# Paged-cache attention layer with rotary embedding and output projection

A Trainium2 kernel in raw Bass, and a series of changes to it. Each change is traced through the code, then its result is given.

A first phase walks one shared list, `tasks`, on every engine: it forms the rows `x0`, projects them into q, k and v in 96 units, normalises and rotates q and k, and stores fp16 high and low parts to DRAM beside the re-staged cache pages. A second phase loops over 32 sequences: the sync engine loads keys and queries, the pool engine gathers values, and the tensor engine scores, transposes and weighs, while the scalar and vector engines do the exponentials, splits and normalisation. The last phase transposes `wo` in eight blocks of four heads through three `wo_nat` slots, multiplies it with the stored attention tiles and adds `x0`. Buffers rotate over one to eight slots, and explicit semaphores order every hand-over between engines and DMAs.

## The inputs

The reference program's inputs, by name, type and shape:

~~~text
x: float32 [32, 32, 512]
itok_B_0_30: int32 [32]
itok_Bx16_0_63: int32 [32, 16]
itok_B_207_1644: int32 [32]
L0_cond_weights: float32 [32, 32, 32]
L1_cond_Wq: float32 [4096, 512]
L1_cond_Wk: float32 [1024, 512]
L1_cond_Wv: float32 [1024, 512]
L1_cond_Wo: float32 [512, 4096]
L1_cond_q_norm_w: float32 [128]
L1_cond_k_norm_w: float32 [128]
L1_cond_k_cache: float32 [64, 32, 8, 128]
L1_cond_v_cache: float32 [64, 32, 8, 128]
~~~

## The kernel

This version passes the check below. Parts that the changes do not touch are left out, as marked.

~~~python
from contextlib import ExitStack
import numpy as np
import concourse.bass as bass
from concourse import mybir
F32 = mybir.dt.float32
F32R = mybir.dt.float32r
F16 = mybir.dt.float16
I32 = mybir.dt.int32
ALU = mybir.AluOpType
ACT = mybir.ActivationFunctionType
SP_ENGINE = mybir.EngineType.SP
AX_X = mybir.AxisListType.X
P = 128
B, SEQ, HID = 32, 32, 512
D, HQ, HK = 128, 32, 8
REP = HQ // HK
PAGES, PSIZE, NPP = 64, 32, 16
L = NPP * PSIZE
KEYS = L + SEQ
SUBJECTS = 32
EPS = 1e-6
SCALE = 1.0 / float(np.sqrt(D))
MASKED = 1e30
HALF_D = D // 2
GB = P // SEQ
NG = B // GB
KC = HID // P
CH = 512
HPC = CH // D
SCALE_BITS = 14
P_SCALE = 2.0**SCALE_BITS
FLOOR_QK, FLOOR_V = 1e-12, 1e-25
BIGGEST = 1e38
SPLIT = 2 * PSIZE
BLK = HPC * SPLIT
NHALF = HK // HPC
NCH = L // P
TWO_PI = 2.0 * np.pi
# ... lines 39 to 41 left out
ROUND_MAGIC = 1.5 * 2.0**23
PI_BELOW = 3.1415925
def words(tile):
    return tile[:].bitcast(F32)
def build(nc, x, seq_idx, table, seqlens, l0_w, wq, wk, wv, wo, qw, kw, k_cache, v_cache,
          ident_d, key_pos_d, inv_freq_d, tok_pos_d, block_mask_d, out):
    persist = ExitStack()
    NKCH = PAGES // GB
    ROWS2 = 2 * P
    NWV = HK * D // ROWS2
    NSCAN = 2 * NKCH + NWV
    NSUM = NSCAN + NG
    NTOP = 4
    QS, KS, VS = 0, 1, 2
    def allocate(stack):
        def sb(name, shape, dt=F32):
            return stack.enter_context(nc.sbuf_tensor(name, shape, dt))
        def psum(name, shape):
            return stack.enter_context(nc.psum_tensor(name, shape, F32))
        return sb, psum
    def sem(name):
        return persist.enter_context(nc.semaphore(name))
    k_pages_t = nc.dram_tensor("k_pages_t", (PAGES, D, NHALF * BLK), F16).ap()
    k_new_t = nc.dram_tensor("k_new_t", (B, D, NHALF * BLK), F16).ap()
    q_t = nc.dram_tensor("q_t", (B, D, HK * BLK), F16).ap()
    v_pages = nc.dram_tensor("v_pages", (PAGES * PSIZE, HK * 2 * D), F16).ap()
    v_new = nc.dram_tensor("v_new", (B, SEQ, HK, 2 * D), F16).ap()
    o_t = nc.dram_tensor("o_t", (B, NHALF, D, HPC * P), F32).ap()
# ... lines 70 to 117 left out
    NCN = 3
# ... lines 119 to 129 left out
    NPJ = 3
# ... lines 131 to 139 left out
    NST = 6
# ... lines 141 to 153 left out
    NPR = 2 * HPC
# ... lines 155 to 158 left out
    NPT = 3
# ... lines 160 to 165 left out
    NTB, NOB = 3, 1
# ... lines 167 to 178 left out
    WOH, NWO = 4, 3
    LAST = HQ // WOH - 1
# ... lines 181 to 186 left out
    NWB = 6
# ... lines 188 to 208 left out
    d_qt = [sem(f"d_qt{i}") for i in range(2)]
    d_vs = [sem(f"d_vs{i}") for i in range(2)]
    d_vn = [sem(f"d_vn{i}") for i in range(2)]
    d_ost = [sem(f"d_ost{i}") for i in range(2)]
    t_qk, v_max, a_exp = sem("t_qk"), sem("v_max"), sem("a_exp")
    v_mask, p_zero = sem("v_mask"), sem("p_zero")
    t_t, a_thi, v_tlo = sem("t_t"), sem("a_thi"), sem("v_tlo")
    t_tn, a_tnhi, v_tnlo = sem("t_tn"), sem("a_tnhi"), sem("v_tnlo")
    t_pv, t_pvn = sem("t_pv"), sem("t_pvn")
    v_rec, v_on, t_to, a_ost = sem("v_rec"), sem("v_on"), sem("t_to"), sem("a_ost")
    d_wo = [sem(f"d_wo{i}") for i in range(NWO)]
    d_of = [sem(f"d_of{i}") for i in range(2)]
    d_out = [sem(f"d_out{i}") for i in range(2)]
    t_w, a_whi, v_wlo = sem("t_w"), sem("a_whi"), sem("v_wlo")
    a_oshi, v_oslo, t_y, v_res = sem("a_oshi"), sem("v_oslo"), sem("t_y"), sem("v_res")
    chunks = [("q", wq, c) for c in range(HK)] + [("k", wk, 0), ("k", wk, 1), ("v", wv, 0), ("v", wv, 1)]
    units = [(c, g) for c in range(len(chunks)) for g in range(NG)]
    NU = len(units)
    NN = NG * (HK + NHALF)
    passes = ([("scan", n) for n in range(NSCAN)] + [("k", n) for n in range(NKCH)]
              + [("v", n) for n in range(NKCH)])
    pass_no = {t: n for n, t in enumerate(passes)}
    tasks = [("tr", "w", 0, kc) for kc in range(KC)]
    for g in range(NG + 1):
        if g < NG:
            tasks.append(("l0", g))
        if g >= 1:
            tasks.append(("tr", "x", g - 1, 0))
    PER_UNIT = {u: [] for u in range(NU)}
    for n in range(NSCAN):
        PER_UNIT[2 + n].append(("scan", n))
    TOPS0 = 3 + NSCAN
    for n, t in enumerate((("tops",), ("top_row",), ("scales",))):
        PER_UNIT[TOPS0 + 2 * n].append(t)
    for h in range(2):
        PER_UNIT[TOPS0 + 6 + 2 * h].append(("k_table", h))
    K0 = TOPS0 + 7
    V0, V1 = 70, NU - 3
    for n in range(NKCH * NHALF):
        PER_UNIT[K0 + n * (V0 - K0) // (NKCH * NHALF)].append(("tr", "k", n // NHALF, n % NHALF))
    for n in range(NKCH):
        PER_UNIT[V0 + n * (V1 - V0) // NKCH].append(("vc", n))
    PREFETCH = NU - 10
    for u in range(NU):
        early = [("norm", u - 1)] if 1 <= u <= NN else []
        late = [("normed", t[1]) for t in early]
        if 2 <= u <= NN + 1:
            late.append(("add", u - 2))
        if 3 <= u <= NN + 2:
            late.append(("post", u - 3))
        tasks += early
        if u >= NN:
            tasks += late
        tasks.append(("proj", u))
        c, g = units[u]
        if c + 1 < len(chunks) and g % 2 == 0:
            tasks.append(("tr", "w", c + 1, g // 2))
        tasks += [t for t in PER_UNIT[u] if t[0] == "tr"]
        if u < NN:
            tasks.append(("root", u))
            tasks += late
        tasks += [t for t in PER_UNIT[u] if t[0] != "tr"]
    jobs = [t for t in tasks if t[0] == "tr"]
    job_no = {t[1:]: n for n, t in enumerate(jobs)}
    NHB = B * NHALF
    NP2 = B * HK
    STEPS = NP2 + 2
    def at(i, place):
        n, rest = divmod(i - place, HPC)
        return n if rest == 0 and 0 <= n < NHB else None
    TO, TN, WN, ON = HPC + 1, 2, 3, HPC
    tjobs = []
    for i in range(STEPS):
        if i < NP2:
            tjobs.append(("t", i))
        if at(i, TO) is not None:
            tjobs.append(("to", at(i, TO)))
        if at(i, TN) is not None:
            tjobs.append(("tn", at(i, TN)))
    tjob_no = {t: n for n, t in enumerate(tjobs)}
    def at_pair(i):
        return (0, L - SEQ)[i % 2]
    def at_old(i):
        return (0, L)[i % 2]
    def at_new(i):
        return (L, L - SEQ)[i % 2]
    def probs_of(i):
        return probs[:, (i % NPR) // 2, (i % 2) * KEYS:(i % 2 + 1) * KEYS]
    def evacuated(eng, n):
        if n < 0:
            return
        kind, i = tjobs[n]
        if kind == "t":
            eng.wait_ge(v_tlo, i + 1)
        elif kind == "tn":
            eng.wait_ge(v_tnlo, i + 1)
        else:
            eng.wait_ge(a_ost, i + 1)
    def all_stored(eng):
        for i in range(NST):
            eng.wait_ge(d_st[i], 16 * (NU // NST))
        for i in range(2):
            eng.wait_ge(d_cst[i], 16 * NKCH)
    def add_residual(dve, g):
        dve.wait_ge(t_y, NHALF * (g + 1))
        if g >= 2:
            dve.wait_ge(d_out[g % 2], 16 * (g // 2))
        dve.tensor_tensor(result[g % 2][:], ps_y[g % 2][:], x0[:, g, :], ALU.add).then_inc(v_res, 1)
    def k_staged(ch):
        return c_stage[ch % 2][:].rearrange("p (a h s f) -> p a h s f", a=GB, h=NHALF, s=2)
    def v_staged(ch):
        return c_stage[ch % 2][:].rearrange("p (j s d) -> p j s d", j=HK, s=2)
    OS_AT = (WOH, WOH * LAST - 1)
    HEADS = HQ // NHALF
    def by_head(tile):
        return tile[:].rearrange("p b (h t) -> p h b t", t=SEQ)
    with persist, nc.Block() as block:
        @block.sync
        def _(sp):
            def load_x(h):
                tiles = slice(h * NG // 2, (h + 1) * NG // 2)
                sp.dma_start(x0[:, tiles, :], x.rearrange("(g a) c t -> (a c) g t", a=GB)[:, tiles, :]).then_inc(d_x, 16)
            for dst, src in ((subj_all, seq_idx), (seq_all, seqlens)):
                sp.dma_start(dst[:], src.rearrange("(a b) -> a b", a=1).to_broadcast((P, B))).then_inc(d_tok, 16)
            sp.dma_start(tok_pos[:], tok_pos_d).then_inc(d_tok, 16)
            sp.dma_start(inv_freq[:], inv_freq_d.to_broadcast((P, HALF_D))).then_inc(d_tok, 16)
            load_x(0)
            sp.dma_start(block_mask[:], block_mask_d).then_inc(d_const, 16)
            sp.dma_start(ident[:], ident_d).then_inc(d_const, 16)
            sp.dma_start(norm_q[:], qw.rearrange("(a d) -> a d", a=1).to_broadcast((P, D))).then_inc(d_const, 16)
            sp.dma_start(norm_k[:], kw.rearrange("(a d) -> a d", a=1).to_broadcast((P, D))).then_inc(d_const, 16)
            sp.dma_start(table_all[:], table.rearrange("(a b) n -> a (b n)", a=1).to_broadcast((P, B * NPP))
                         ).then_inc(d_const, 16)
            def load_w(c):
                _, w, k = chunks[c]
                if c >= 2:
                    sp.wait_ge(t_tr, job_no[("w", c - 2, KC - 1)] + 1)
                sp.dma_start(w_nat[c % 2][:], w[k * CH:(k + 1) * CH, :].rearrange("(j p) h -> p j h", p=P)
                             ).then_inc(d_w[c % 2], 16)
            def load_c(n):
                what, ch = passes[n]
                if what == "scan" and ch >= 2 * NKCH:
                    r0 = ROWS2 * (ch - 2 * NKCH)
                    src = wv[r0:r0 + ROWS2, :].rearrange("(p a) h -> p (a h)", a=2)
                else:
                    cache = v_cache if what == "v" or what == "scan" and ch >= NKCH else k_cache
                    ch %= NKCH
                    src = cache[GB * ch:GB * (ch + 1)].rearrange("a t h d -> (a t) (h d)")
                sp.dma_start(c_nat[n % NCN][:], src).then_inc(d_c[n % NCN], 16)
            def load_keys(b):
                s = b % 2
                if b >= 2:
                    sp.wait_ge(t_qk, HK * (b - 1))
                sp.dma_start(qt[s][:].rearrange("p j f -> p (j f)"), q_t[b]).then_inc(d_qt[s], 16)
                sp.dma_start(kt[s][:, NPP, :], k_new_t[b]).then_inc(d_kt[s], 16)
                _, pages = nc.values_load_multi_w_load_instructions(
                    page_ids[0:1, b * NPP:(b + 1) * NPP], engines=[SP_ENGINE], min_val=0, max_val=PAGES - 1,
                    skip_runtime_bounds_check_because="page_ids is clamped to the pages on the vector engine")
                for pg, page in enumerate(pages):
                    sp.dma_start(kt[s][:, pg, :], k_pages_t[bass.ds(page, 1)].rearrange("a d f -> (a d) f")
                                 ).then_inc(d_kt[s], 16)
            def load_new_v(b):
                s = b % 2
                if b >= 2:
                    sp.wait_ge(t_pvn, NHALF * (b - 1))
                for j in range(4):
                    sp.dma_start(vn[s][SEQ * j:SEQ * (j + 1), :, j % 2],
                                 v_new[b].rearrange("t (m j) f -> j t m f", j=2)[j % 2]).then_inc(d_vn[s], 16)
# ... lines 377 to 383 left out
            for t in tasks:
                if t == ("proj", PREFETCH):
                    for i in range(NST):
                        sp.wait_ge(d_st[i], 16 * len(range(i, NN, NST)))
                    for i in range(2):
                        sp.wait_ge(d_cst[i], 16 * NKCH // 2)
                    sp.wait_ge(v_rope, 4)
                    sp.wait_ge(v_vrow, 1)
                    load_keys(0)
                if t[:2] == ("tr", "k") and t[3] == NHALF - 1:
# ... lines 394 to 398 left out
                    load_c(pass_no["k", ch] + NCN)
                if t[0] == "vc":
                    ch = t[1]
                    sp.wait_ge(v_vclo, ch + 1)
                    sp.dma_start(v_pages[P * ch:P * (ch + 1)], c_stage[ch % 2][:]).then_inc(d_cst[ch % 2], 16)
                    if ch + NCN < NKCH:
                        load_c(pass_no["v", ch] + NCN)
                if t[0] == "scan":
                    sp.wait_ge(a_scan, t[1] + 1)
                    load_c(t[1] + NCN)
                if t[0] == "proj":
                    c, g = units[t[1]]
                    if g == 0 and c + 2 < len(chunks):
                        load_w(c + 2)
                if t[0] == "proj" and t[1] >= NN:
                    u = t[1]
                    c, g = units[u]
                    sp.wait_ge(v_proj, u + 1)
                    k = HPC * chunks[c][2]
                    sp.dma_start(v_new[GB * g:GB * (g + 1), :, k:k + HPC].rearrange("b t j f -> (b t) (j f)"),
                                 stage[u % NST][:]).then_inc(d_st[u % NST], 16)
                if t[0] == "post":
                    u = t[1]
                    c, g = units[u]
                    kind, _, k = chunks[c]
                    sp.wait_ge(v_rtlo, u + 1)
                    dst = (q_t if kind == "q" else k_new_t)[GB * g:GB * (g + 1), :, k * BLK:(k + 1) * BLK]
                    sp.dma_start(dst.rearrange("b d f -> d b f"), stage[u % NST][:].rearrange("p (b f) -> p b f", b=GB)
                                 ).then_inc(d_st[u % NST], 16)
            def load_wo(k):
                if k >= NWO:
                    sp.wait_ge(t_w, WOH * (k - NWO + 1))
                sp.dma_start(wo_nat[k % NWO][:],
                             wo[:, k * WOH * D:(k + 1) * WOH * D].rearrange("(j p) f -> p j f", p=P)
                             ).then_inc(d_wo[k % NWO], 16)
            def store_o(n):
                sp.wait_ge(a_ost, n + 1)
                sp.dma_start(o_t[n // NHALF, n % NHALF], o_stage[n % 2][:]).then_inc(d_ost[n % 2], 16)
            all_stored(sp)
            sp.wait_ge(p_zero, 4)
            load_new_v(0)
            sp.wait_ge(d_vs[0], 16 * NCH)
            for b in range(B):
                if b + 1 < B:
                    load_keys(b + 1)
                    load_new_v(b + 1)
                if 0 <= b - (B - 2 - NWO) < NWO:
                    load_wo(b - (B - 2 - NWO))
                if b >= 1:
                    store_o(2 * b - 2)
                    store_o(2 * b - 1)
            store_o(NHB - 2)
            store_o(NHB - 1)
            for i in range(2):
                sp.wait_ge(d_ost[i], 16 * NHB // 2)
            def load_of(m):
                g, h = divmod(m, NHALF)
                if m >= 2:
                    sp.wait_ge(v_oslo, m - 1)
                sp.dma_start(of[m % 2][:], o_t[GB * g:GB * (g + 1), h].rearrange("b d f -> d b f")
                             ).then_inc(d_of[m % 2], 16)
            load_of(0)
            load_of(1)
            for k in range(NWO, HQ // WOH):
                load_wo(k)
            for m in range(NG * NHALF):
                if m >= 2:
                    load_of(m)
                if m % NHALF == 1 and m // NHALF >= 1:
                    g = m // NHALF - 1
                    sp.wait_ge(v_res, g + 1)
                    sp.dma_start(out[GB * g:GB * (g + 1)].rearrange("b s t -> (b s) t"), result[g % 2][:]
                                 ).then_inc(d_out[g % 2], 16)
            g = NG - 1
            sp.wait_ge(v_res, g + 1)
            sp.dma_start(out[GB * g:GB * (g + 1)].rearrange("b s t -> (b s) t"), result[g % 2][:]
                         ).then_inc(d_out[g % 2], 16)
            for i in range(2):
                sp.wait_ge(d_out[i], 16 * NG // 2)
        @block.gpsimd
        def _(pool):
            pool.wait_ge(v_rows, GB)
            for g in range(NG):
                pool.indirect_dma_start(w_gath[:, g, :], None, l0_w.rearrange("s c d -> (s c) d"),
                                        bass.IndirectOffsetOnAxis(ap=w_rows[:, g:g + 1], axis=0)
                                        ).then_inc(d_gath, 16)
            for i in range(2):
                pool.memset(mask[i][:], 0.0).then_inc(p_zero, 1)
                pool.memset(vn[i][:], 0.0).then_inc(p_zero, 1)
            for t in tasks:
                if t[0] != "normed":
                    continue
                u = t[1]
                c, g = units[u]
                kind = chunks[c][0]
                pool.wait_ge(v_rope, 2 if kind == "q" else 4)
                pool.wait_ge(v_proj, u + 1)
                if u >= 2:
                    pool.wait_ge(v_roped, u - 1)
                s = u % 2
                a_tab = rope_a[kind][:, g:g + 1, :].to_broadcast((P, HPC, D))
                pool.tensor_tensor(rot_a[s][:], normed[s][:], a_tab, ALU.mult)
                for h in range(2):
                    b_tab = rope_b[kind][:, g:g + 1, h * HALF_D:(h + 1) * HALF_D].to_broadcast((P, HPC, HALF_D))
                    last = pool.tensor_tensor(rot_b[s][:, :, h * HALF_D:(h + 1) * HALF_D],
                                              normed[s][:, :, (1 - h) * HALF_D:(2 - h) * HALF_D], b_tab, ALU.mult)
                last.then_inc(p_rot, 1)
            def load_v(b):
                if b >= 2:
                    pool.wait_ge(t_pv, HK * (b - 1))
                for c in range(NCH):
                    pool.indirect_dma_start(vs[b % 2][:, c].rearrange("p j s d -> p (j s d)"), None, v_pages,
                                            bass.IndirectOffsetOnAxis(
                                                ap=v_row[:, b * NCH + c:b * NCH + c + 1], axis=0)
                                            ).then_inc(d_vs[b % 2], 16)
            for i in range(2):
                pool.wait_ge(d_cst[i], 16 * NKCH)
            pool.wait_ge(t_proj, NU)
            load_v(0)
            pool.wait_ge(d_kt[1], 16 * (NPP + 1))
            for b in range(B):
                if b + 1 < B:
                    load_v(b + 1)
        @block.scalar
        def _(act):
            act.wait_ge(v_ang, 1)
            act.activation(sin_t[:], red_a[:], ACT.Sin)
            act.activation(cos_t[:], red_b[:], ACT.Sin).then_inc(a_sin, 1)
            act.wait_ge(d_const, 16 * 5)
            for i, w in enumerate((norm_q, norm_k)):
                act.activation(squares[i][:, 0, :], w[:], ACT.Abs, accum_out=norm_sums[:, i:i + 1]).then_inc(a_nsum, 1)
            for t in tasks:
                if t[0] == "tr":
                    n = job_no[t[1:]]
                    act.wait_ge(t_tr, n + 1)
                    src = ps_tr[n % 2][:]
                    if t[1] == "x":
                        act.activation(squares[t[2] % 2][:].rearrange("p h d -> p (h d)"), x0[:, t[2], :], ACT.Abs,
                                       accum_out=abs_sums[:, NSCAN + t[2]:NSCAN + t[2] + 1]).then_inc(a_xsum, 1)
                        act.activation(x0t_hi[:, :, t[2] * P:(t[2] + 1) * P],
                                       src.rearrange("p (k t) -> p k t", k=KC), ACT.Copy).then_inc(a_trhi, 1)
# ... lines 540 to 549 left out
                elif t[0] == "scan":
                    n = t[1]
                    act.wait_ge(d_c[n % NCN], 16 * (n // NCN + 1))
                    act.activation(c_nat[n % NCN][:], c_nat[n % NCN][:], ACT.Abs,
                                   accum_out=abs_sums[:, n:n + 1]).then_inc(a_scan, 1)
                elif t[0] == "vc":
                    ch = t[1]
                    n = pass_no["v", ch]
                    act.wait_ge(d_c[n % NCN], 16 * (n // NCN + 1))
                    act.wait_ge(d_cst[ch % 2], 16 * ((NKCH + ch) // 2))
                    act.activation(v_staged(ch)[:, :, 0, :], c_nat[n % NCN][:].rearrange("p (j d) -> p j d", j=HK),
                                   ACT.Copy, scale=scale[:, VS:VS + 1]).then_inc(a_vchi, 1)
                elif t[0] == "proj":
# ... lines 563 to 569 left out
                    else:
                        if u == 0:
                            act.wait_ge(a_xsum, NG)
                        for j in range(HPC):
                            last = act.activation(squares[u % 2][:, j, :], ps_proj[u % NPJ][:, j * D:(j + 1) * D],
                                                  ACT.Square, accum_out=sum_sq[u % NPJ][:, j:j + 1])
                        last.then_inc(a_proj, 1)
                elif t[0] == "root":
                    u = t[1]
# ... lines 579 to 589 left out
            def exp(i):
                act.wait_ge(v_max, i + 1)
                if i % HPC == 0 and i >= NPR:
                    act.wait_ge(v_rec, i // HPC - 1)
                pr = probs_of(i)
                act.activation(pr, pr, ACT.Exp, bias=neg_max[:, i % NPR:i % NPR + 1], scale=-1.0,
                               accum_out=row_sum[:, i % NPR:i % NPR + 1]).then_inc(a_exp, 1)
            def t_hi(i):
                act.wait_ge(t_t, i + 1)
                if i >= NPT:
                    act.wait_ge(t_pv, i - NPT + 1)
                act.activation(pt_hi[i % NPT][:].rearrange("p c r -> p (c r)"), ps_t[tjob_no["t", i] % NTB][:],
                               ACT.Copy, scale=P_SCALE).then_inc(a_thi, 1)
            def tn_hi(n):
                act.wait_ge(t_tn, n + 1)
                if n >= 2:
                    act.wait_ge(t_pvn, n - 1)
                act.activation(ptn[n % 2][0:2 * SEQ].rearrange("p m r -> p (m r)"),
                               ps_t[tjob_no["tn", n] % NTB][0:2 * SEQ, 0:2 * P], ACT.Copy, scale=P_SCALE
                               ).then_inc(a_tnhi, 1)
            def o_out(n):
                act.wait_ge(t_to, n + 1)
                if n >= 2:
                    act.wait_ge(d_ost[n % 2], 16 * (n // 2))
                act.activation(o_stage[n % 2][:], ps_t[tjob_no["to", n] % NTB][:], ACT.Copy).then_inc(a_ost, 1)
            exp(0)
# ... lines 616 to 625 left out
            for i in range(2):
                act.wait_ge(d_ost[i], 16 * NHB // 2)
            def split_hi(m):
                act.wait_ge(d_of[m % 2], 16 * (m // 2 + 1))
                if m >= 2:
                    act.wait_ge(t_y, m - 1)
                act.activation(os_hi[m % 2][:], by_head(of[m % 2]), ACT.Copy).then_inc(a_oshi, 1)
            for h in range(HQ):
                act.wait_ge(t_w, h + 1)
                act.activation(wot_hi[:, h, :], ps_w[h % NWB][:], ACT.Copy).then_inc(a_whi, 1)
                if h == OS_AT[0]:
                    split_hi(0)
# ... lines 638 to 642 left out
        def _(dve):
            chain = [0]
            def link(ins):
                chain[0] += 1
                ins.then_inc(v_chain, 1)
                dve.wait_ge(v_chain, chain[0])
            dve.memset(d_eps[:], D * EPS).then_inc(v_eps, 1)
# ... lines 650 to 683 left out
            def set_scale(cols, floor):
                link(dve.tensor_scalar(bound[:, cols], bound[:, cols], floor, BIGGEST, ALU.max, ALU.min))
                link(dve.tensor_scalar(power[:, cols].bitcast(I32), bound[:, cols].bitcast(I32), 0x7F800000, None,
                                       ALU.bitwise_and))
                link(dve.tensor_scalar(scale[:, cols].bitcast(I32), power[:, cols].bitcast(I32), -1.0,
                                       float((254 + SCALE_BITS) << 23), ALU.mult, ALU.add))
                return dve.tensor_scalar(unscale[:, cols], power[:, cols], 2.0**-SCALE_BITS, None, ALU.mult)
            def half(t, h):
                return t[:, h * HALF_D:(h + 1) * HALF_D].rearrange("p (a f) -> p a f", a=1
                                                                  ).to_broadcast((P, NG, HALF_D))
            def rope_tables(kind, w, h):
                lo, hi = h * HALF_D, (h + 1) * HALF_D
                dve.tensor_tensor(rope_a[kind][:, :, lo:hi], cos_t[:], half(w, h), ALU.mult)
                dve.tensor_tensor(rope_b[kind][:, :, lo:hi], (nsin_t, sin_t)[h][:], half(w, 1 - h), ALU.mult
                                  ).then_inc(v_rope, 1)
# ... lines 699 to 710 left out
            def small_step():
                if pending:
                    dve.wait_ge(v_chain, chain[0])
                    pending.pop(0)().then_inc(v_chain, 1)
                    chain[0] += 1
            def start_norm(u):
                s, m = u % 2, u % NPJ
                dve.wait_ge(a_root, u + 1)
                pending.extend([
                    lambda: dve.reciprocal(rough[s][:], root[m][:]),
                    lambda: dve.tensor_tensor(newton[s][:], rough[s][:], rough[s][:], ALU.mult),
                    lambda: dve.scalar_tensor_tensor(newton[s][:], sum_sq[m][:], D * EPS, newton[s][:], ALU.add, ALU.mult),
                    lambda: dve.tensor_scalar(newton[s][:], newton[s][:], -0.5, 1.5, ALU.mult, ALU.add),
                    lambda: dve.tensor_tensor(rstd[s][:], newton[s][:], rough[s][:], ALU.mult)])
                small_step()
            for t in tasks:
# ... lines 727 to 821 left out
                elif t[0] == "post":
# ... lines 823 to 826 left out
                    dve.tensor_tensor(st[:, :, 1], src, st[:, :, 0], ALU.subtract).then_inc(v_rtlo, 1)
            dve.wait_ge(t_proj, NU)
            dve.wait_ge(p_rot, NN)
            dve.wait_ge(d_const2, 16)
            dve.wait_ge(p_zero, 4)
            def make_mask(b):
                dve.tensor_scalar(mask[b % 2][:, SEQ:SEQ + L], key_pos[:], seq_f[:, b:b + 1], mask_val[:, 0:1],
                                  ALU.is_ge, ALU.mult).then_inc(v_mask, 1)
                dve.wait_ge(v_mask, b + 1)
            def masked_max(i):
                dve.wait_ge(t_qk, i + 1)
                if i >= NPR:
                    dve.wait_ge(t_t, i - NPR + 1)
                    dve.wait_ge(t_tn, i // HPC - 1)
                dve.tensor_tensor_reduce(out=probs_of(i), in0=ps_s[i % 2][:, at_pair(i):at_pair(i) + KEYS],
                                         in1=mask[(i // HK) % 2][:, SEQ * (1 - i % 2):SEQ * (1 - i % 2) + KEYS],
                                         scale=s_unscale[:, 0:1], scalar=3.0e38,
                                         op0=ALU.add, op1=ALU.min,
                                         accum_out=neg_max[:, i % NPR:i % NPR + 1]).then_inc(v_max, 1)
            def t_lo(i):
                dve.wait_ge(a_thi, i + 1)
                dve.scalar_tensor_tensor(pt_lo[i % NPT][:].rearrange("p c r -> p (c r)"), ps_t[tjob_no["t", i] % NTB][:],
                                         P_SCALE, pt_hi[i % NPT][:].rearrange("p c r -> p (c r)"),
                                         ALU.mult, ALU.subtract).then_inc(v_tlo, 1)
            def tn_lo(n):
                dve.wait_ge(a_tnhi, n + 1)
                dve.scalar_tensor_tensor(ptn[n % 2][2 * SEQ:4 * SEQ].rearrange("p m r -> p (m r)"),
                                         ps_t[tjob_no["tn", n] % NTB][0:2 * SEQ, 0:2 * P], P_SCALE,
                                         ptn[n % 2][0:2 * SEQ].rearrange("p m r -> p (m r)"), ALU.mult, ALU.subtract
                                         ).then_inc(v_tnlo, 1)
            def reciprocals(n):
                dve.wait_ge(a_exp, HPC * (n + 1))
                link(dve.reciprocal(recip[n % 2][:], row_sum[:, HPC * (n % 2):HPC * (n % 2) + HPC]))
                dve.tensor_scalar(recip[n % 2][:], recip[n % 2][:], o_unscale[:, 0:1], None, ALU.mult).then_inc(v_rec, 1)
            def normalise(n):
                dve.wait_ge(t_pv, HPC * (n + 1))
                dve.wait_ge(t_pvn, n + 1)
                dve.wait_ge(v_rec, n + 1)
                if n >= 2:
                    dve.wait_ge(t_to, n - 1)
                dve.tensor_tensor(o_norm[n % 2][:], ps_o[n % NOB][:],
                                  recip[n % 2][:].rearrange("p (h a) -> p h a", a=1).to_broadcast((P, HPC, D)),
                                  ALU.mult).then_inc(v_on, 1)
# ... lines 870 to 885 left out
            for i in range(2):
                dve.wait_ge(d_ost[i], 16 * NHB // 2)
            def split_lo(m):
                dve.wait_ge(a_oshi, m + 1)
                dve.tensor_tensor(os_lo[m % 2][:], by_head(of[m % 2]), os_hi[m % 2][:], ALU.subtract).then_inc(v_oslo, 1)
            for h in range(HQ):
                dve.wait_ge(a_whi, h + 1)
                dve.tensor_tensor(wot_lo[:, h, :], ps_w[h % NWB][:], wot_hi[:, h, :], ALU.subtract).then_inc(v_wlo, 1)
                if h == OS_AT[0]:
                    split_lo(0)
# ... lines 896 to 904 left out
        def _(pe):
            def products(ps, pairs, first=True, last=True):
                for n, (a, b) in enumerate(pairs):
                    ins = pe.matmul(ps, a, b, start=first and n == 0, stop=last and n == len(pairs) - 1)
                return ins
            pe.wait_ge(d_const, 16 * 5)
            for t in tasks:
# ... lines 912 to 919 left out
                elif t[0] == "tr":
# ... lines 921 to 933 left out
                    for j, s in enumerate(srcs):
# ... lines 935 to 937 left out
                        last = pe.transpose(dst, s, ident[:])
                    last.then_inc(t_tr, 1)
                elif t[0] == "proj":
                    u = t[1]
# ... lines 942 to 949 left out
                    for k in range(KC):
                        hi, lo = x0t_hi[:, k, tok], x0t_lo[:, k, tok]
                        wh, wl = wt_hi[c % 2][:, k, :], wt_lo[c % 2][:, k, :]
                        pairs += [(hi, wh), (hi, wl), (lo, wh)]
                    products(ps_proj[u % NPJ][:], pairs).then_inc(t_proj, 1)
                elif t[0] == "top_row":
                    pe.wait_ge(v_tops, NTOP)
# ... lines 957 to 960 left out
                elif t[0] == "post":
# ... lines 962 to 965 left out
                    for j in range(HPC):
                        last = pe.transpose(ps_rt[u % 2][:, j * P:(j + 1) * P], roped[u % 2][:, j, :], ident[:])
                    last.then_inc(t_rt, 1)
            pe.wait_ge(v_proj, NU)
            def scores(i):
                b, jj = divmod(i, HK)
                s = b % 2
                if jj == 0:
                    pe.wait_ge(d_kt[s], 16 * (NPP + 1) * (b // 2 + 1))
                    pe.wait_ge(d_qt[s], 16 * (b // 2 + 1))
                if i >= 2:
# ... lines 977 to 981 left out
                for n2, (a, b) in enumerate(((0, 0), (0, 1), (1, 0))):
                    pe.matmul(old, q[:, a], k[:, b, 0:NPP], start=n2 == 0, stop=n2 == 2)
                    ins = pe.matmul(new, q[:, a], k[:, b, NPP], start=n2 == 0, stop=n2 == 2)
                ins.then_inc(t_qk, 1)
            def transpose_p(i):
                pe.wait_ge(a_exp, i + 1)
                evacuated(pe, tjob_no["t", i] - NTB)
                for c in range(NCH):
                    ins = pe.transpose(ps_t[tjob_no["t", i] % NTB][:, c * P:(c + 1) * P],
                                       probs_of(i)[:, SEQ * (i % 2) + c * P:SEQ * (i % 2) + (c + 1) * P], ident[:])
                ins.then_inc(t_t, 1)
            def transpose_new(n):
                pe.wait_ge(a_exp, HPC * (n + 1))
                evacuated(pe, tjob_no["tn", n] - NTB)
                for m in range(2):
                    ins = pe.transpose(ps_t[tjob_no["tn", n] % NTB][0:2 * SEQ, m * P:(m + 1) * P],
                                       probs[:, 2 * (n % 2) + m, L:L + 2 * SEQ], ident[:])
                ins.then_inc(t_tn, 1)
            def weigh(i):
                b, j = divmod(i, HK)
                n = i // HPC
                if j == 0:
                    pe.wait_ge(d_vs[b % 2], 16 * NCH * (b // 2 + 1))
                if i % HPC == 0 and n >= NOB:
                    pe.wait_ge(v_on, n - NOB + 1)
                pe.wait_ge(v_tlo, i + 1)
                for c in range(NCH):
                    v = vs[b % 2][:, c, j]
                    for k, (p, part) in enumerate(((pt_hi, 0), (pt_hi, 1), (pt_lo, 0))):
                        ins = pe.matmul(ps_o[n % NOB][:, i % HPC, :], p[i % NPT][:, c, :], v[:, part, :],
                                        start=i % HPC == 0 and c == 0 and k == 0, stop=False, skip_group_check=True)
                ins.then_inc(t_pv, 1)
            def weigh_new(n):
                b, h = divmod(n, NHALF)
                if h == 0:
                    pe.wait_ge(d_vn[b % 2], 64 * (b // 2 + 1))
                pe.wait_ge(v_tnlo, n + 1)
                for m in range(2):
                    v = vn[b % 2][:, 2 * h + m]
                    for rows, part in ((4 * SEQ, 0), (2 * SEQ, 1)):
                        ins = pe.matmul(ps_o[n % NOB][:, 2 * m:2 * m + 2, :], ptn[n % 2][0:rows, m, :],
                                        v[0:rows, :, part * D:(part + 1) * D], start=False, stop=False,
                                        skip_group_check=True)
                ins.then_inc(t_pvn, 1)
            def transpose_o(n):
                pe.wait_ge(v_on, n + 1)
                evacuated(pe, tjob_no["to", n] - NTB)
                for j in range(HPC):
                    ins = pe.transpose(ps_t[tjob_no["to", n] % NTB][:, j * P:(j + 1) * P], o_norm[n % 2][:, j, :], ident[:])
                ins.then_inc(t_to, 1)
            scores(0)
            scores(1)
            for i in range(STEPS):
# ... lines 1035 to 1037 left out
                    scores(i + 2)
                if 1 <= i <= NP2:
                    weigh(i - 1)
                if at(i, TO) is not None:
                    transpose_o(at(i, TO))
                if at(i, TN) is not None:
                    transpose_new(at(i, TN))
                if at(i, WN) is not None:
                    weigh_new(at(i, WN))
            pe.wait_ge(a_ost, NHB)
            def head_products(m, h, **group):
                g, hf = divmod(m, NHALF)
                hi, lo = (o[m % 2][:, h].rearrange("p b t -> p (b t)") for o in (os_hi, os_lo))
                wh, wl = wot_hi[:, hf * HEADS + h, :], wot_lo[:, hf * HEADS + h, :]
                return products(ps_y[g % 2][:], [(hi, wh), (hi, wl), (lo, wh)], **group)
            for h in range(HQ):
                k, hh = divmod(h, WOH)
                pe.wait_ge(d_wo[k % NWO], 16 * (k // NWO + 1))
                if h >= NWB:
                    pe.wait_ge(v_wlo, h - NWB + 1)
                for j in range(KC):
                    ins = pe.transpose(ps_w[h % NWB][:, j * P:(j + 1) * P], wo_nat[k % NWO][:, j, hh * D:(hh + 1) * D],
                                       ident[:])
                ins.then_inc(t_w, 1)
                n = h - (HQ - HEADS)
                if n >= 0:
                    pe.wait_ge(v_oslo, 1)
                    pe.wait_ge(v_wlo, n + 1)
                    ins = head_products(0, n, first=n == 0, last=False)
            ins.then_inc(t_y, 1)
            pe.wait_ge(v_wlo, HQ)
            for m in range(1, NG * NHALF):
                g, hf = divmod(m, NHALF)
                pe.wait_ge(v_oslo, m + 1)
                if hf == 0 and g >= 2:
                    pe.wait_ge(v_res, g - 1)
                for h in range(HEADS):
                    ins = head_products(m, h, first=hf == 0 and h == 0, last=hf == NHALF - 1 and h == HEADS - 1)
                ins.then_inc(t_y, 1)
_INS = ["x", "itok_B_0_30", "itok_Bx16_0_63", "itok_B_207_1644", "L0_cond_weights", "L1_cond_Wq", "L1_cond_Wk",
        "L1_cond_Wv", "L1_cond_Wo", "L1_cond_q_norm_w", "L1_cond_k_norm_w", "L1_cond_k_cache", "L1_cond_v_cache"]
def constants():
    theta = np.float32(10000.0)
    inv_freq = np.float32(1) / np.power(theta, np.arange(0, D, 2, dtype=np.float32) / np.float32(D))
    part = np.arange(P)
    return {
        "ident": np.eye(P, dtype=np.float32),
        "key_pos": np.arange(L, dtype=np.float32)[None, :],
        "inv_freq": inv_freq.astype(np.float32)[None, :],
        "tok_pos": (part % SEQ).astype(np.float32)[:, None],
        "block_mask": (part[:, None] // SEQ == np.arange(GB)[None, :]).astype(np.float32),
    }
def kernel(**inputs):
    import concourse.bacc as bacc
    from concourse.bass_utils import run_bass_kernel_spmd
    nc = bacc.Bacc("TRN2", target_bir_lowering=False, num_devices=1)
    arrays, args = {}, []
    given = [(n, np.ascontiguousarray(inputs[n])) for n in _INS] + list(constants().items())
    for name, a in given:
        arrays[f"in_{name}"] = a
        args.append(nc.dram_tensor(f"in_{name}", a.shape, mybir.dt.from_np(a.dtype), kind="ExternalInput").ap())
    out = nc.dram_tensor("out_0", (B, SEQ, HID), F32, kind="ExternalOutput").ap()
# ... lines 1100 to 1103 left out
~~~

## The check

Each version is built for the chip and then run in the instruction-level simulator with its race detector on. The run must end, and the outputs must be finite and agree with the reference within bounds. A version can fail by a data race (a PSUM bank conflict among them), a semaphore race, a deadlock, NaN or inf, wrong values, a read of memory that it has not written, or a refusal by the build. The simulator fills memory that was never written with NaN and refuses most reads of bytes that still belong to an earlier tile.

## Change 1, to the kernel above

~~~diff
--- before.py
+++ after.py
@@ -318,7 +318,7 @@
         return c_stage[ch % 2][:].rearrange("p (a h s f) -> p a h s f", a=GB, h=NHALF, s=2)
     def v_staged(ch):
         return c_stage[ch % 2][:].rearrange("p (j s d) -> p j s d", j=HK, s=2)
-    OS_AT = (WOH, WOH * LAST - 1)
+    OS_AT = (3 * WOH - 1, WOH * LAST - 1)
     HEADS = HQ // NHALF
     def by_head(tile):
         return tile[:].rearrange("p b (h t) -> p h b t", t=SEQ)
@@ -437,7 +437,6 @@
             all_stored(sp)
             sp.wait_ge(p_zero, 4)
             load_new_v(0)
-            sp.wait_ge(d_vs[0], 16 * NCH)
             for b in range(B):
                 if b + 1 < B:
                     load_keys(b + 1)
@@ -515,7 +514,7 @@
                 pool.wait_ge(d_cst[i], 16 * NKCH)
             pool.wait_ge(t_proj, NU)
             load_v(0)
-            pool.wait_ge(d_kt[1], 16 * (NPP + 1))
+            pool.wait_ge(d_kt[1], 16 * (NPP // 2))
             for b in range(B):
                 if b + 1 < B:
                     load_v(b + 1)
~~~

The change splits the first attention tile later in the output phase, drops the sync engine's wait on `d_vs[0]`, and lowers the pool engine's wait on `d_kt[1]` to `16 * (NPP // 2)`. Two things are to be checked: whether `load_v(1)` needs nothing that a partial count of `d_kt[1]` leaves open, and whether `load_keys(1)` and `load_new_v(1)` are ordered safely without `d_vs[0]`.

`load_v(1)` gathers rows of `v_pages` through `v_row` into `vs[1]`, and the stores to `v_pages` are covered by `pool.wait_ge(d_cst[i], 16 * NKCH)`. `load_keys(1)` writes `qt[1]` and `kt[1]`. The gathers need none of those bytes, so on a chip the wait would only set their pace.

The count is what breaks. `load_keys(1)` issues one DMA from `k_new_t` and sixteen page DMAs, each adding 16 to `d_kt[1]`, with no wait on it between them: 17 increments, 272 in all. The pool engine now asks for 16 * 8 = 128. The Trainium skill, "DMA: Bandwidth & Descriptors", states that completion is not FIFO per issuing engine and that an intermediate value does not tell which bytes have landed. Different groups of the 17 DMAs can therefore meet 128.

On the sync engine, `all_stored(sp)` covers all 96 unit stores and `p_zero` at 4 covers the clearing of `vn[1]`, while `d_vs[0]` counts gathers into `vs[0]`. That side holds, but the wait on `d_kt[1]` is a semaphore race.

Verdict: it fails with a semaphore race.

Result: the version failed with a semaphore race.

~~~text
SemaphoreRace: Pool (I-5051) waits for semaphore $151 d_kt1 >= 128, which can be met by SP (I-586) (incremented it to 16), SP (I-624) (incremented it to 32), SP (I-629) (incremented it to 48), SP (I-634) (incremented it to 64), SP (I-639) (incremented it to 80), SP (I-644) (incremented it to 96), SP (I-649) (incremented it to 112), SP (I-654) (incremented it to 128) and also by SP (I-654) (incremented it to 128), SP (I-659) (incremented it to 144), SP (I-664) (incremented it to 160), SP (I-669) (incremented it to 176), SP (I-674) (incremented it to 192), SP (I-679) (incremented it to 208), SP (I-684) (incremented it to 224), SP (I-689) (incremented it to 240): on hardware the wait may pass after either.
~~~

## Change 2, to the kernel above

~~~diff
--- before.py
+++ after.py
@@ -318,7 +318,7 @@
         return c_stage[ch % 2][:].rearrange("p (a h s f) -> p a h s f", a=GB, h=NHALF, s=2)
     def v_staged(ch):
         return c_stage[ch % 2][:].rearrange("p (j s d) -> p j s d", j=HK, s=2)
-    OS_AT = (WOH, WOH * LAST - 1)
+    OS_AT = (3 * WOH - 1, WOH * LAST - 1)
     HEADS = HQ // NHALF
     def by_head(tile):
         return tile[:].rearrange("p b (h t) -> p h b t", t=SEQ)
@@ -437,7 +437,6 @@
             all_stored(sp)
             sp.wait_ge(p_zero, 4)
             load_new_v(0)
-            sp.wait_ge(d_vs[0], 16 * NCH)
             for b in range(B):
                 if b + 1 < B:
                     load_keys(b + 1)
@@ -449,18 +448,20 @@
                     store_o(2 * b - 1)
             store_o(NHB - 2)
             store_o(NHB - 1)
-            for i in range(2):
-                sp.wait_ge(d_ost[i], 16 * NHB // 2)
             def load_of(m):
                 g, h = divmod(m, NHALF)
                 if m >= 2:
                     sp.wait_ge(v_oslo, m - 1)
                 sp.dma_start(of[m % 2][:], o_t[GB * g:GB * (g + 1), h].rearrange("b d f -> d b f")
                              ).then_inc(d_of[m % 2], 16)
+            load_wo(NWO)
+            for i in range(2):
+                sp.wait_ge(d_ost[i], 16 * NHB // 2)
             load_of(0)
-            load_of(1)
-            for k in range(NWO, HQ // WOH):
+            for k in range(NWO + 1, HQ // WOH):
                 load_wo(k)
+                if k == NWO + 2:
+                    load_of(1)
             for m in range(NG * NHALF):
                 if m >= 2:
                     load_of(m)
@@ -515,7 +516,7 @@
                 pool.wait_ge(d_cst[i], 16 * NKCH)
             pool.wait_ge(t_proj, NU)
             load_v(0)
-            pool.wait_ge(d_kt[1], 16 * (NPP + 1))
+            pool.wait_ge(t_pv, 3)
             for b in range(B):
                 if b + 1 < B:
                     load_v(b + 1)
@@ -1056,24 +1057,21 @@
                 if h >= NWB:
                     pe.wait_ge(v_wlo, h - NWB + 1)
                 for j in range(KC):
-                    ins = pe.transpose(ps_w[h % NWB][:, j * P:(j + 1) * P], wo_nat[k % NWO][:, j, hh * D:(hh + 1) * D],
+                    ins = pe.transpose(ps_w[h % NWB][:, j * P:(j + 1) * P], wo_nat[k % 2][:, j, hh * D:(hh + 1) * D],
                                        ident[:])
                 ins.then_inc(t_w, 1)
-                n = h - (HQ - HEADS)
-                if n >= 0:
-                    pe.wait_ge(v_oslo, 1)
-                    pe.wait_ge(v_wlo, n + 1)
-                    ins = head_products(0, n, first=n == 0, last=False)
-            ins.then_inc(t_y, 1)
             pe.wait_ge(v_wlo, HQ)
-            for m in range(1, NG * NHALF):
+            for m in range(NG * NHALF):
                 g, hf = divmod(m, NHALF)
                 pe.wait_ge(v_oslo, m + 1)
                 if hf == 0 and g >= 2:
                     pe.wait_ge(v_res, g - 1)
-                for h in range(HEADS):
-                    ins = head_products(m, h, first=hf == 0 and h == 0, last=hf == NHALF - 1 and h == HEADS - 1)
-                ins.then_inc(t_y, 1)
+                pairs = []
+                for h in range(HQ // NHALF):
+                    hi, lo = (o[m % 2][:, h].rearrange("p b t -> p (b t)") for o in (os_hi, os_lo))
+                    wh, wl = wot_hi[:, hf * (HQ // NHALF) + h, :], wot_lo[:, hf * (HQ // NHALF) + h, :]
+                    pairs += [(hi, wh), (hi, wl), (lo, wh)]
+                products(ps_y[g % 2][:], pairs, first=hf == 0, last=hf == NHALF - 1).then_inc(t_y, 1)
 _INS = ["x", "itok_B_0_30", "itok_Bx16_0_63", "itok_B_207_1644", "L0_cond_weights", "L1_cond_Wq", "L1_cond_Wk",
         "L1_cond_Wv", "L1_cond_Wo", "L1_cond_q_norm_w", "L1_cond_k_norm_w", "L1_cond_k_cache", "L1_cond_v_cache"]
 def constants():
~~~

The change alters start-up waits, reorders the `load_wo` and `load_of` calls, reads `wo_nat[k % 2]` in the weight transposes, and moves all of tile 0's output products after them. Two things are to be checked: whether the sync engine's waits on `t_w` ahead of `load_of(0)` and `load_of(1)` close no cycle, and whether each transpose reads the `wo_nat` slot that `load_wo(k)` filled.

`load_wo(NWO)` waits for `t_w` at 4, after every `store_o` is issued. Blocks 0 to 2 were loaded at `b` = 27, 28 and 29, so the tensor engine can finish heads 0 to 3. `load_of(0)` follows. `load_of(1)` stands behind `load_wo(5)`, which needs `t_w` at 12; head 11 asks for `v_wlo` at 6, and the scalar and vector engines reach the first split only after head 11. No cycle closes.

`load_wo(k)` fills `wo_nat[k % NWO]` with `NWO` = 3, and the tensor engine waits on `d_wo[k % NWO]`, yet the transposes read `wo_nat[k % 2]`. Blocks 0 and 1 agree. At `k` = 2, head 8, the wait is on `d_wo[2]` but the read is of `wo_nat[0]`.

`load_wo(3)` also writes `wo_nat[0]`, released once `t_w` is 4, and takes `d_wo[0]` from 16 to 32. Before head 8 the tensor engine has waited for `d_wo[0]` only at 16. The read and that write are unordered: a data race. The slot is also the wrong one, since block 2 lies in `wo_nat[2]`.

Verdict: it fails with a data race.

Result: the version failed with a data race.

~~~text
RaceCondition: Single-core race (core 0)
READ(wo_nat1) without proper synchronization with prior op WRITE(wo_nat1) that updates d_wo0 to 32, but this READ only waited on d_wo0 >= 16. The prior op is SDMA packets on HWDGE queue of SP (qSPDynamicHW) engines 0,1,2,3,4,5,6,7,8,9,10,11,12,13,14,15 (#991 on engine 0).
Prior Instruction I-4466 :  SP DMACopy wait:S[t_w]>=4 out=[dt.float32@wo_nat1_set:[[2048, 128], [512, 4], [1, 512]]] in=[dt.float32@in_L1_cond_Wo_set+1536:[[4096, 128], [524288, 4], [1, 512]]] queue=qSPDynamicHW mode=Copy oob_is_err=True cce_op=AluOpType.bypass single_packet=False ant_dge_precooked=True  update:S[d_wo0]+=16
[cut]
~~~

## Change 3, to the kernel above

~~~diff
--- before.py
+++ after.py
@@ -247,7 +247,7 @@
     for n in range(NKCH * NHALF):
         PER_UNIT[K0 + n * (V0 - K0) // (NKCH * NHALF)].append(("tr", "k", n // NHALF, n % NHALF))
     for n in range(NKCH):
-        PER_UNIT[V0 + n * (V1 - V0) // NKCH].append(("vc", n))
+        PER_UNIT[V0 + n * (NU - V0) // NKCH].append(("vc", n))
     PREFETCH = NU - 10
     for u in range(NU):
         early = [("norm", u - 1)] if 1 <= u <= NN else []
@@ -261,7 +261,7 @@
             tasks += late
         tasks.append(("proj", u))
         c, g = units[u]
-        if c + 1 < len(chunks) and g % 2 == 0:
+        if c + 1 < len(chunks) and g % 2 == 1:
             tasks.append(("tr", "w", c + 1, g // 2))
         tasks += [t for t in PER_UNIT[u] if t[0] == "tr"]
         if u < NN:
@@ -318,7 +318,7 @@
         return c_stage[ch % 2][:].rearrange("p (a h s f) -> p a h s f", a=GB, h=NHALF, s=2)
     def v_staged(ch):
         return c_stage[ch % 2][:].rearrange("p (j s d) -> p j s d", j=HK, s=2)
-    OS_AT = (WOH, WOH * LAST - 1)
+    OS_AT = (3 * WOH - 1, WOH * LAST - 1)
     HEADS = HQ // NHALF
     def by_head(tile):
         return tile[:].rearrange("p b (h t) -> p h b t", t=SEQ)
@@ -437,7 +437,6 @@
             all_stored(sp)
             sp.wait_ge(p_zero, 4)
             load_new_v(0)
-            sp.wait_ge(d_vs[0], 16 * NCH)
             for b in range(B):
                 if b + 1 < B:
                     load_keys(b + 1)
@@ -515,7 +514,7 @@
                 pool.wait_ge(d_cst[i], 16 * NKCH)
             pool.wait_ge(t_proj, NU)
             load_v(0)
-            pool.wait_ge(d_kt[1], 16 * (NPP + 1))
+            pool.wait_ge(t_pv, 3)
             for b in range(B):
                 if b + 1 < B:
                     load_v(b + 1)
~~~

The change spreads the `vc` tasks up to `NU`, moves weight transposes to odd `g`, splits the first attention tile later, drops a `d_vs[0]` wait, and paces the pool engine by `t_pv`. Two things are to be checked: whether the new task order completes each chunk's weight transposes before its first `proj`, and whether `t_pv` can reach 3 before `load_v(1)` is issued.

All five engines walk the one list `tasks`. For `g` = 1, 3, 5, 7 the entry `("tr", "w", c + 1, g // 2)` is appended behind `("proj", u)`, giving `kc` 0 to 3; the last follows unit (c, 7) and precedes unit (c + 1, 0). `job_no` is numbered from the same list, and `load_w(c + 2)` at unit (c, 0) waits for job `("w", c, KC - 1)`, listed earlier. Each chunk's four transposes thus precede its first `proj`. The `vc` tasks fall on units 70 to 94, below `NU` = 96.

`t_pv` reaches 3 through `weigh(0)` to `weigh(2)`. They need `d_vs[0]` at 64, the four gathers of `load_v(0)` issued before the pool's wait, and `v_tlo` up to 3. `t_hi` waits on `t_pv` only from `i` = 3. The scores and `transpose_new(0)` ahead of `weigh(2)` belong to sequence 0; `vs[1]` is first read by `weigh(8)`. The wait opens without `load_v(1)`.

Without `d_vs[0]`, `all_stored(sp)` and `p_zero` still precede the slot 1 loads. The split after head 11 precedes the `v_oslo` wait at head 16.

Verdict: it passes the check.

Result: the version passed the check.

## Change 4, on top of change 3

~~~diff
--- before.py
+++ after.py
@@ -247,7 +247,7 @@
     for n in range(NKCH * NHALF):
         PER_UNIT[K0 + n * (V0 - K0) // (NKCH * NHALF)].append(("tr", "k", n // NHALF, n % NHALF))
     for n in range(NKCH):
-        PER_UNIT[V0 + n * (NU - V0) // NKCH].append(("vc", n))
+        PER_UNIT[V0 + n * (V1 - V0) // NKCH].append(("vc", n))
     PREFETCH = NU - 10
     for u in range(NU):
         early = [("norm", u - 1)] if 1 <= u <= NN else []
@@ -261,7 +261,7 @@
             tasks += late
         tasks.append(("proj", u))
         c, g = units[u]
-        if c + 1 < len(chunks) and g % 2 == 1:
+        if c + 1 < len(chunks) and g % 2 == 0:
             tasks.append(("tr", "w", c + 1, g // 2))
         tasks += [t for t in PER_UNIT[u] if t[0] == "tr"]
         if u < NN:
@@ -441,8 +441,9 @@
                 if b + 1 < B:
                     load_keys(b + 1)
                     load_new_v(b + 1)
-                if 0 <= b - (B - 2 - NWO) < NWO:
-                    load_wo(b - (B - 2 - NWO))
+                if b == B - 2:
+                    load_wo(0)
+                    load_wo(1)
                 if b >= 1:
                     store_o(2 * b - 2)
                     store_o(2 * b - 1)
@@ -458,7 +459,7 @@
                              ).then_inc(d_of[m % 2], 16)
             load_of(0)
             load_of(1)
-            for k in range(NWO, HQ // WOH):
+            for k in range(2, HQ // WOH):
                 load_wo(k)
             for m in range(NG * NHALF):
                 if m >= 2:
~~~

The change restores the earlier placement of `vc` tasks and weight transposes, loads `wo` blocks 0 and 1 at `b == B - 2`, and starts the later `load_wo` loop at 2. Two things are to be checked: whether every block is loaded exactly once, as the waits on `d_wo` count, and whether `load_wo(2)`, issued after `load_of(1)`, depends on no wait that it must itself release.

Blocks 0 and 1 are loaded at `b` = 30, and `for k in range(2, HQ // WOH):` loads 2 to 7: eight calls for eight blocks. `d_wo[0]` rises to 16, 32, 48 by blocks 0, 3, 6, `d_wo[1]` likewise by 1, 4, 7, and `d_wo[2]` to 16, 32 by 2, 5. The tensor engine's `16 * (k // NWO + 1)` is therefore block k's own increment. From `k` = 3 the wait on `t_w` holds each overwrite until block k - 3 has been transposed.

`load_wo(2)` has `k` below `NWO`, so it carries no `t_w` wait. The calls `load_of(0)` and `load_of(1)` before it have `m` below 2 and no `v_oslo` wait, and the `d_ost` counts come from stores already issued. Heads 0 to 7 need no block beyond 0 and 1. The `v_oslo` wait at head 16 needs `of[0]`, already requested. No wait ahead of `load_wo(2)` on the sync engine depends on it or on a later call.

With even `g`, the transposes of chunk c + 1 follow units (c, 0), (c, 2), (c, 4), (c, 6), ahead of (c + 1, 0). The `vc` tasks fall on units 70 to 91.

Verdict: it passes the check.

Result: the version passed the check.

## Change 5, on top of change 4

~~~diff
--- before.py
+++ after.py
@@ -441,9 +441,8 @@
                 if b + 1 < B:
                     load_keys(b + 1)
                     load_new_v(b + 1)
-                if b == B - 2:
-                    load_wo(0)
-                    load_wo(1)
+                if 0 <= b - (B - 2 - NWO) < NWO:
+                    load_wo(b - (B - 2 - NWO))
                 if b >= 1:
                     store_o(2 * b - 2)
                     store_o(2 * b - 1)
~~~

The change replaces the two `load_wo` calls at `b == B - 2` with one call per sequence over `NWO` sequences, and leaves the later loop starting at 2. Two things are to be checked: whether the early loads find their `wo_nat` slots free, and whether the two loops together load each block once, so that `d_wo[k % NWO]` matches the tensor engine's waits.

With `B` = 32 and `NWO` = 3, the new condition calls `load_wo(0)`, `load_wo(1)` and `load_wo(2)` at `b` = 27, 28 and 29. They fill three different slots, whose transposes come after `pe.wait_ge(a_ost, NHB)` and behind waits on `d_wo`. The early calls themselves meet free slots.

The later loop is still `for k in range(2, HQ // WOH):`, so block 2 is loaded a second time. `load_wo` waits on `t_w` only when `k >= NWO`, and 2 is below 3, so this second write of `wo_nat[2]` has no guard against readers. It takes `d_wo[2]` from 16 to 32.

At head 8 the tensor engine asks for `d_wo[2]` at 16, which the early load alone satisfies, and then transposes from `wo_nat[2]` while the second copy may still be writing there. That is a data race. A second fault comes later, at head 20: block 5 waits for 32, which the duplicate meets in place of `load_wo(5)`, so block 2's columns can be read as block 5's.

Verdict: it fails with a data race.

Result: the version failed with a data race.

~~~text
RaceCondition: Single-core race (core 0)
READ(wo_nat0) without proper synchronization with prior op WRITE(wo_nat0) that updates d_wo2 to 32, but this READ only waited on d_wo2 >= 16. The prior op is SDMA packets on HWDGE queue of SP (qSPDynamicHW) engines 0,1,2,3,4,5,6,7,8,9,10,11,12,13,14,15 (#993 on engine 0).
Prior Instruction I-4469 :  SP DMACopy out=[dt.float32@wo_nat0_set:[[2048, 128], [512, 4], [1, 512]]] in=[dt.float32@in_L1_cond_Wo_set+1024:[[4096, 128], [524288, 4], [1, 512]]] queue=qSPDynamicHW mode=Copy oob_is_err=True cce_op=AluOpType.bypass single_packet=False ant_dge_precooked=True  update:S[d_wo2]+=16
[cut]
~~~
